# A change to a kernel

A Trainium2 kernel in raw Bass. Each change is traced through the code before it is run; then its result is given, and at the end why.

## The inputs

The reference program's inputs, by name, type and shape:

~~~text
L0_attn_hidden_states: float32 [1, 2048, 1024]
L0_attn_wq: float32 [1024, 1024]
L0_attn_bq: float32 [1024]
L0_attn_wk: float32 [1024, 1024]
L0_attn_bk: float32 [1024]
L0_attn_wv: float32 [1024, 1024]
L0_attn_bv: float32 [1024]
L0_attn_wl: float32 [1024, 1024]
L0_attn_bl: float32 [1024]
L0_ffn_w1: float32 [2752, 1024]
L0_ffn_w2: float32 [2752, 1024]
L0_ffn_w3: float32 [1024, 2752]
~~~

## The kernel

This version passes the check below. Parts that the changes do not touch are left out, as marked.

~~~python
from contextlib import ExitStack
import numpy as np
import concourse.bass as bass
from concourse import mybir
F32 = mybir.dt.float32
F16 = mybir.dt.float16
I32 = mybir.dt.int32
I8 = mybir.dt.int8
ALU = mybir.AluOpType
ACT = mybir.ActivationFunctionType
AX = mybir.AxisListType
ALL_MAX = bass.bass_isa.ReduceOp.max
P = 128
QUAD = 32
BANK = 512
# ... lines 16 to 25 left out
LEVELS = len(NF4) - 1
BOUNDS = (NF4[:-1] + NF4[1:]) * np.float32(0.5)
def strict_compare(bound):
# ... lines 29 to 31 left out
    for k in range(2000):
# ... lines 33 to 35 left out
        if best is None or off < best[0]:
# ... lines 37 to 42 left out
SIGN_RING = 5
class Count:
# ... lines 45 to 51 left out
    def wait(self, eng):
        eng.wait_ge(self.sem, self.base + self.off)
def layer(nc, x, wq, bq, wk, bk, wv, bv, w1, w2, w3, out):
    TOK, E = x.shape[-2:]
    FF = w1.shape[0]
    HD = QUAD
    HEADS = E // HD
    C = E // P
    T = TOK // P
    SB = TOK // BANK
    FT = FF // P
    REST = FF - FT * P
    NB = E // BLOCK
    HALVES = E // BANK
    GROUP = 2
    UNITS = 3 * (FT + 1)
    x_dram = x.rearrange("a s e -> (a s) e")
    x1_dram = nc.dram_tensor("x1", [TOK, E], F32).ap()
    x2_hi_dram = nc.dram_tensor("x2_hi_dram", [TOK, E], F16).ap()
    x2_lo_dram = nc.dram_tensor("x2_lo_dram", [TOK, E], F16).ap()
    with ExitStack() as whole:
        def sem(name):
            return whole.enter_context(nc.semaphore(name))
        def keep(name, shape, dt=F32):
            return whole.enter_context(nc.sbuf_tensor(name, shape, dt))
        bank = whole.enter_context(nc.psum_tensor("bank", [P, 8, BANK], F32))
# ... lines 78 to 80 left out
        absmax = keep("absmax", [P, FT + 1, 3, NB])
# ... lines 82 to 98 left out
        def both(attend_program, feed_program, eng):
            feed = feed_program(eng)
            attend_program(eng, feed)
# ... lines 102 to 119 left out
def attention(nc, g):
    C, T, E, NB, FT, REST, HEADS, HD, HALVES = (g[k] for k in "C T E NB FT REST HEADS HD HALVES".split())
    bank, ident, sem = g["bank"], g["ident"], g["sem"]
# ... lines 123 to 126 left out
    x_dram, x1_dram, x2_hi_dram, x2_lo_dram = (g[k] for k in "x_dram x1_dram x2_hi_dram x2_lo_dram".split())
    w_qkv = [g["wq"], g["wk"], g["wv"]]
    b_qkv = [g["bq"], g["bk"], g["bv"]]
    w1, w2, w3 = g["w1"], g["w2"], g["w3"]
    seq = Count(dve_seq)
# ... lines 132 to 139 stand in the diff
        with nc.sbuf_tensor("w_raw0", [P, C, E], F32) as w_raw0:
            pass
        bias = sb("bias", [P, 3, E])
        x_nat = sb("x_nat", [P, 2, E])
        x_res = sb("x_res", [P, E])
        xT_hi = sb("xT_hi", [P, 2, C, P], F16)
        xT_lo = sb("xT_lo", [P, 2, C, P], F16)
# ... lines 147 to 172 left out
        def moments(dve, rows, part, mv, ve, ready):
            for h in range(2):
                last = nc.vector.bn_stats(part[:, h], rows[:, h * BANK:(h + 1) * BANK])
# ... lines 176 to 191 left out
        def turn(rows, done):
            for h in range(2):
                for c in range(4 * h, 4 * h + 4):
                    last = nc.tensor.transpose(bank[:, TURN + h, (c % 4) * P:(c % 4 + 1) * P], rows[:, c * P:(c + 1) * P], ident[:])
                last.then_inc(done, 1)
        def split_hi(act, n, hi, turned, hi_done):
            for h in range(2):
                act.wait_ge(turned, 2 * n + h + 1)
                nc.scalar.activation(hi[:, 4 * h:4 * h + 4].rearrange("p c s -> p (c s)"), bank[:, TURN + h],
                                     ACT.Copy, scale=X_SCALE).then_inc(hi_done, 1)
        def split_lo(dve, n, lo, hi, hi_done, lo_done):
            for h in range(2):
                dve.wait_ge(hi_done, 2 * n + h + 1)
                nc.vector.scalar_tensor_tensor(lo[:, 4 * h:4 * h + 4].rearrange("p c s -> p (c s)"), bank[:, TURN + h], X_SCALE,
                                               hi[:, 4 * h:4 * h + 4].rearrange("p c s -> p (c s)"),
                                               ALU.mult, ALU.subtract).then_inc(lo_done, 1)
        RING = 4
        FILLS = C * 2
        PART = C // LOADS
# ... lines 211 to 213 left out
        with (nc.sbuf_tensor("w_raw1", [P, C, E], F32) as w_raw1, nc.sbuf_tensor("w_raw2", [P, C, E], F32) as w_raw2,
              nc.sbuf_tensor("part_max", [P, 3, LOADS], F32) as part_max,
              nc.sbuf_tensor("lo_abs", [P, E], F16) as lo_abs, nc.Block() as block):
            w_raw = [w_raw0, w_raw1, w_raw2]
            @block.sync
            def _(sp):
                for m in range(3):
                    rows = w_qkv[m].rearrange("(t p) d -> p t d", p=P)
                    for k in range(LOADS):
                        part = slice(k * PART, (k + 1) * PART)
# ... lines 224 to 227 left out
                for m in range(3):
                    sp.dma_start(bias[:, m], b_qkv[m].rearrange("(o n) -> o n", o=1).to_broadcast([P, E])).then_inc(bias_in, 16)
# ... lines 230 to 248 left out
            def _(dve):
# ... lines 250 to 256 left out
                def find_scale(m):
                    col = slice(m, m + 1)
# ... lines 259 to 268 left out
                for k in range(LOADS):
                    look(0, k)
                find_scale(0)
                for m in range(3):
                    dve.wait_ge(scale_set, m + 1)
# ... lines 274 to 280 stand in the diff
                        if m < 2 and f in LOOKS:
                            look(m + 1, LOOKS[f])
                        elif m < 2 and f == SCALE:
                            find_scale(m + 1)
                        elif m == 2 and f == STATS:
# ... lines 286 to 288 left out
                split_lo(dve, 0, xT_lo[:, 0], xT_hi[:, 0], x_hi_done, x_lo_done)
                dve.wait_ge(lo_looked, 3 * C)
                nc.vector.tensor_reduce(lo_sum[:, 0:1], lo_sums[:], AX.X, ALU.max).then_inc(lo_sum_ready, 1)
            @block.scalar
            def _(act):
                def look_at_lo(q):
# ... lines 295 to 301 stand in the diff
                    for f in range(FILLS):
# ... lines 303 to 309 stand in the diff
                split_hi(act, 0, xT_hi[:, 0], x_turned, x_hi_done)
                look_at_lo(3 * C - 1)
            @block.tensor
            def _(pe):
                pe.wait_ge(consts_set, 5 + LEVELS)
                for m in range(3):
                    for k in range(LOADS):
                        pe.wait_ge(w_in[m][k], 16)
                    for f in range(FILLS):
                        n = m * FILLS + f
                        c, half = f // 2, f % 2
                        if n >= RING:
                            pe.wait_ge(w_lo_done, n - RING + 1)
                        for j in range(BANK // P):
                            t = half * (BANK // P) + j
                            last = nc.tensor.transpose(bank[:, n % RING, j * P:(j + 1) * P],
# ... lines 326 to 329 left out
        x2_hi = sb("x2_hi", [P, C, P], F16)
        x2_lo = sb("x2_lo", [P, C, P], F16)
        qkv = sb("qkv", [P, 3, E])
# ... lines 333 to 338 left out
        flipped = sb("flipped", [P, E])
        ff_raw = sb("ff_raw", [P, E])
# ... lines 341 to 345 left out
        projected = sem("projected")
# ... lines 347 to 369 left out
        absmax_done = sem("absmax_done")
        PROJ_RING = 4
        mixing = bank[:, 4:6].rearrange("p b n -> p (b n)")
        scores = mixing.rearrange("p (t h) -> p t h", h=HEADS)
        context = mixing.rearrange("p (t d) -> p t d", d=HD)
        quadrants = [slice(a * QUAD, (a + 1) * QUAD) for a in range(P // QUAD)]
        LOOP = (T - 4) // 2
# ... lines 377 to 404 stand in the diff
                sp.wait_ge(absmax_done, j + 1)
                if m == 2:
                    sp.sem_inc(held, 1)
                if m < 2:
                    sp.dma_start(ff_raw[0:rows], (w1, w2)[m][bass.ds(first, rows), :]).then_inc(ff_in, 16)
                else:
                    sp.dma_start(ff_raw[:, 0:C * rows].rearrange("p (t h) -> p t h", t=C),
# ... lines 412 to 418 stand in the diff
                if normalize and not (it is None and n + 2 >= T):
                    sp.wait_ge(x_turned, 2 * n + 2)
                    load_x(sp, n + 2, u)
                for look in todo[:1]:
                    load_ff(*look)
                if end:
                    sp.wait_ge(res_done, n - 1)
                    sp.dma_start(x1_dram[bass.ds((n - 2) * P, P), :], x_res[:]).then_inc(x1_out, 16)
                for look in todo[1:4]:
                    load_ff(*look)
# ... lines 429 to 434 stand in the diff
                    sp.wait_ge(x2_lo_done, 2 * n)
# ... lines 436 to 442 stand in the diff
            sp.wait_ge(x1_out, 16 * T)
            sp.wait_ge(x2_out, 32 * (T + 1))
        def gpsimd(pool, feed):
            def step(n, u, it, project=True, normalize=True, attend=True, end=True, feed=None):
                if normalize:
                    inv_std(pool, n + 1)
                if end:
                    pool.wait_ge(ctx_ready, n - 1)
                    pool.wait_ge(res_in, 16 * (n - 1))
                    nc.gpsimd.tensor_tensor(x_res[:], x_res[:], flipped[:], ALU.add).then_inc(res_done, 1)
                    pool.wait_ge(var2_ready, n - 1)
                    nc.gpsimd.tensor_tensor(rstd2[:], var_eps2[:], power[:, 0:1], ALU.pow).then_inc(rstd2_ready, 1)
                if feed and attend:
                    next(feed)
# ... lines 457 to 463 stand in the diff
                i = 2 * m + h
                cols = slice(h * BANK, (h + 1) * BANK)
                dve.wait_ge(projected, 6 * n + i + 1)
                nc.vector.scalar_tensor_tensor(qkv[:, m, cols], bank[:, (6 * u + i) % PROJ_RING], un_scale[:, m:m + 1],
                                               bias[:, m, cols], ALU.mult, ALU.add).then_inc(evacuated, 1)
            def look_at(tile, m, j, rows):
                dve.wait_ge(ff_in, 16 * (j + 1))
                if m < 2:
                    part, blocks = slice(0, rows), NB
                else:
                    part, blocks = slice(0, P), C * rows // BLOCK
# ... lines 475 to 478 left out
                nc.vector.tensor_reduce(to, ff_raw[part, 0:blocks * BLOCK].rearrange("p (b e) -> p b e", e=BLOCK),
                                        AX.X, ALU.max, apply_absolute_value=True).then_inc(absmax_done, 1)
            def step(n, u, it, project=True, normalize=True, attend=True, end=True, feed=None):
                todo = looks(n, u, it)
# ... lines 483 to 485 left out
                if it is not None:
                    seq.at(before_loop + it * (2 * MARKS) + u * MARKS)
# ... lines 488 to 495 left out
                if attend:
# ... lines 497 to 499 left out
                                        qkv[:, 2].rearrange("p (h d) -> p d h", d=HD)).then_inc(v_ready, 1)
                if normalize:
                    norm_apply(dve, n + 1, 1 - u)
                look()
# ... lines 504 to 518 stand in the diff
                    seq.wait(dve)
                    nc.vector.tensor_tensor(probs[:], scores, row_max[:].unsqueeze(2).to_broadcast([P, QUAD, HEADS]),
                                            ALU.subtract).then_inc(centered, 1)
                    if feed:
                        next(feed)
# ... lines 524 to 528 left out
                if feed:
                    next(feed)
                if attend:
                    dve.wait_ge(exp_done, n)
                    if end:
                        dve.wait_ge(res_done, n - 1)
                    nc.vector.transpose(flipped[:].rearrange("p (t h) -> p t h", h=HEADS), probs[:]).then_inc(p_ready, 1)
                if normalize:
                    split_lo(dve, n + 1, xT_lo[:, 1 - u], xT_hi[:, 1 - u], x_hi_done, x_lo_done)
                if attend:
# ... lines 539 to 545 stand in the diff
                    if not (it is None and n == 0):
# ... lines 547 to 552 stand in the diff
                look()
                if project:
                    evacuate(n, u, 1, 1)
                    dve.wait_ge(evacuated, 6 * n + 4)
                    nc.vector.transpose(kT[:].rearrange("p t h -> p h t"),
# ... lines 558 to 568 stand in the diff
                    assert seq.off == MARKS
                    if u == 1:
                        seq.at(before_loop + LOOP * 2 * MARKS)
            before_loop = 3 * 4 + 2 * 2 + 2 + 5
            dve.sem_inc(absmax_done, 1)
# ... lines 574 to 577 left out
            dve.wait_ge(bias_in, 48)
            all_steps(dve, step, feed)
        def scalar(act, feed):
            def place(diag, compact, done):
                for rows in quadrants:
# ... lines 583 to 595 stand in the diff
                if attend:
                    act.wait_ge(p_ready, n)
# ... lines 598 to 603 stand in the diff
                if project:
                    act.wait_ge(q_ready, n + 1)
# ... lines 606 to 611 stand in the diff
            def project_one(n, u, it, m, with_lo, between=None):
                for h in range(2):
                    i = 2 * m + h
                    to = bank[:, (6 * u + i) % PROJ_RING]
                    cols = slice(h * BANK, (h + 1) * BANK)
                    if not (it is None and n == 0 and i < PROJ_RING):
# ... lines 618 to 627 stand in the diff
                        ins = nc.tensor.matmul(to, x, w, start=j == 0, stop=j == len(passes) - 1)
                        if j == len(passes) - 1:
                            ins.then_inc(projected, 1)
                        slot = h * len(passes) + j - skip
                        if between and slot >= 0:
                            between(slot * QUAD // slots, (slot + 1) * QUAD // slots)
            def step(n, u, it, project=True, normalize=True, attend=True, end=True, feed=None,
# ... lines 635 to 653 left out
                if project:
                    pe.wait_ge(x_lo_done, 2 * n + 2)
                    project_one(n, u, it, 0, with_lo, score if attend else None)
                elif attend:
                    score(0, QUAD)
                if normalize:
# ... lines 660 to 663 left out
                if project:
                    project_one(n, u, it, 1, with_lo)
                if end:
                    pe.wait_ge(normed2, n - 1)
                    if normalize:
                        pe.wait_ge(x_lo_done, 2 * (n + 2))
                    else:
                        pe.wait_ge(x2_lo_done, 2 * (n - 1))
                    turn(x_res[:], x2_turned)
                if project:
# ... lines 674 to 693 stand in the diff
    C, T, E, NB, FT, REST, SB, HALVES, GROUP, UNITS = (g[k] for k in "C T E NB FT REST SB HALVES GROUP UNITS".split())
    bank, ident, sem = g["bank"], g["ident"], g["sem"]
    absmax, compare_bias, power = (g[k] for k in "absmax compare_bias power".split())
    top, top_all, pow2, inv_pow2, w_scale, un_scale = (g[k] for k in "top top_all pow2 inv_pow2 w_scale un_scale".split())
    x1_dram, x2_hi_dram, x2_lo_dram, out = (g[k] for k in "x1_dram x2_hi_dram x2_lo_dram out".split())
# ... lines 699 to 701 left out
    ROUNDS = (FT + 1) // GROUP
    ST_BLOCK = BANK // P
    UNIT = ((0, 0), (1, 0), (0, 1), (1, 1), (2, 0), (2, 1), (0, 2), (1, 2), (0, 3))
    AHEAD = 3
    WINDOWS = 6
    STEP_STARTS = (0, 16, 32, 48, 64, 77, 6 * LEVELS)
    with ExitStack() as mine:
# ... lines 709 to 724 stand in the diff
        acc = sb("acc", [P, T, E])
        spare = codes[:, 1]
        squares = spare[:, 0:(FT + 1) * 2 * NB].rearrange("p (t m b) -> p t m b", m=2, b=NB)
        norms = spare[:, (FT + 1) * 2 * NB:][:, 0:(FT + 1) * 2].rearrange("p (t m) -> p t m", m=2)
        norm_prod = spare[:, (FT + 1) * 2 * (NB + 1):][:, 0:FT + 1]
# ... lines 730 to 758 left out
        def down_bank(st, h):
            return bank[:, (GATE, UP)[h]] if st % 2 == 0 else bank[:, DOWN + h]
        def rows_of(m, size):
            return (size, E) if m < 2 else (P, C * size)
        def per_block(table, r, v, size):
            m, ahead = UNIT[v]
            rows, cols = rows_of(m, size)
# ... lines 766 to 769 left out
            return part.unsqueeze(2).to_broadcast([rows, cols // BLOCK, BLOCK])
        def rounds(eng, body):
            with eng.Fori(0, ROUNDS - 2) as r:
                body(r, FULL)
            body(ROUNDS - 2, (P, P, P, REST))
            body(ROUNDS - 1, (P, REST, 0, 0))
# ... lines 776 to 780 left out
        FULL = (P, P, P, P)
        first_units = [[(v, k) for k in range(LEVELS)] for v in range(AHEAD)]
        def portion(steps, i, n):
            return steps[i * len(steps) // n:(i + 1) * len(steps) // n]
        def ring(v, k):
            return (LEVELS * v + k) % SIGN_RING
        def split_parts(w12T, w3T, m, par, h, size):
            if m == 1 and size < P:
                return (w12T[:, par, 0, 4 * h:4 * h + 4, size:2 * size],
                        bank[:, TURN + h].rearrange("p (c s) -> p c s", s=P)[:, :, 0:size])
            if m < 2:
                return (w12T[:, par, m, 4 * h:4 * h + 4, 0:size],
                        bank[:, TURN + h].rearrange("p (c s) -> p c s", s=P)[:, :, 0:size])
            return w3T[0:size, par, h * BANK:(h + 1) * BANK], bank[0:size, TURN + h]
        def sync(sp):
            def load(r, v, size):
                m, ahead = UNIT[v]
                rows, cols = rows_of(m, size)
# ... lines 799 to 804 left out
                if m < 2:
                    sp.dma_start(w_nat[0:rows, slot], (w1, w2)[m][bass.ds(first, rows), :]).then_inc(w_in[slot], 16)
                else:
                    sp.dma_start(w_nat[:, slot, 0:cols].rearrange("p (t h) -> p t h", t=C),
# ... lines 809 to 812 left out
                        load(r, AHEAD + w, size_of(AHEAD + w, sizes))
            def load_tokens(b):
                tiles = slice(b * ST_BLOCK, (b + 1) * ST_BLOCK)
                for part, dram in ((x2T_hi, x2_hi_dram), (x2T_lo, x2_lo_dram)):
                    sp.dma_start(part[:, tiles].rearrange("p t c s -> p t (c s)"),
# ... lines 818 to 823 stand in the diff
            yield
            for b in range(1, SB):
                load_tokens(b)
            rounds(sp, body)
            for st in range(T):
                sp.wait_ge(down_read[0], (ROUNDS - 1) * T + st + 3)
                sp.wait_ge(summed, (ROUNDS - 1) * T + st + 1 + 2)
                sp.dma_start(out_dram[st * P:(st + 1) * P, :], acc[:, st]).then_inc(stored, 16)
            sp.wait_ge(stored, 16 * T)
        def gpsimd(pool):
            def divide(r, v, size):
                m, _ = UNIT[v]
                rows, cols = rows_of(m, size)
                slot = v % 2
                pool.wait_ge(w_in[slot], (r * 3 + v // 2 + 1) * 16)
                part = w_nat[0:rows, slot, 0:cols].rearrange("p (b e) -> p b e", e=BLOCK)
                nc.gpsimd.tensor_tensor(part, part, per_block(inv_absmax, r, v, size), ALU.mult).then_inc(divided, 1)
            def times_absmax(r, v, size):
                rows, cols = rows_of(UNIT[v][0], size)
                pool.wait_ge(sign_used, (r * 6 + v + 1) * LEVELS + SIGN_RING)
                part = codes[0:rows, v % 2, 0:cols].rearrange("p (b e) -> p b e", e=BLOCK)
                nc.gpsimd.tensor_tensor(part, part, per_block(absmax, r, v, size), ALU.mult).then_inc(rounded, 1)
            def hidden_lo(r, p, sb_, rows):
                tile, par = r * 2 + p, sb_ % 2
                cols = slice(sb_ * BANK, (sb_ + 1) * BANK)
                pool.wait_ge(h_hi_done, tile * SB + sb_ + 1)
                nc.gpsimd.tensor_tensor(hT_lo[0:rows, p, cols], hidden[0:rows, par], hT_hi[0:rows, p, cols],
                                        ALU.subtract).then_inc(h_lo_done[par], 1)
            def add_down(r, st):
                pool.wait_ge(acc_in, 16 * SB)
                pool.wait_ge(down_read[1], r * T + st + 3)
                nc.gpsimd.tensor_tensor(acc[:, st, BANK:], acc[:, st, BANK:], down_part[:, st % 2], ALU.add).then_inc(summed, 1)
            def body(r, sizes):
                for w in range(WINDOWS):
# ... lines 858 to 867 left out
                    else:
                        for i in range(T // 2):
                            add_down(r, (w - 4) * (T // 2) + i)
# ... lines 871 to 873 left out
            pool.wait_ge(inv_ready, 1)
            divide(0, 0, P)
            pool.wait_ge(ff_max, 1)
            nc.gpsimd.partition_all_reduce(top_all[:], top[:], P, ALL_MAX).then_inc(ff_max_all, 1)
# ... lines 878 to 883 stand in the diff
            for v in range(1, AHEAD):
                divide(0, v + 1, P)
                times_absmax(0, v, P)
            pool.wait_ge(inv_ready, 2)
            rounds(pool, body)
        def scalar(act):
            def compare(r, steps, sizes):
                for v, k in steps:
                    size = size_of(v, sizes)
                    rows, cols = rows_of(UNIT[v][0], size)
                    unit = r * 6 + v
                    if k == 0:
                        act.wait_ge(divided, unit + 1)
                    act.wait_ge(sign_used, unit * LEVELS + k + 1)
                    nc.scalar.activation(signs[0:rows, ring(v, k), 0:cols], w_nat[0:rows, v % 2, 0:cols], ACT.Sign,
                                         scale=COMPARE[k][0], bias=compare_bias[0:rows, k:k + 1]).then_inc(sign_set, 1)
            def turned_hi(r, v, size):
                m, ahead = UNIT[v]
                par = ahead % 2
                for h in range(HALVES):
                    act.wait_ge(w_turned, (r * 6 + v) * HALVES + h + 1)
                    dst, src = split_parts(w12T_hi, w3T_hi, m, par, h, size)
                    nc.scalar.activation(dst, src, ACT.Copy).then_inc(w_hi_done, 1)
            def silu(r, p, sb_, rows):
# ... lines 908 to 910 left out
                nc.scalar.activation(hidden[0:rows, par], bank[0:rows, GATE + par], ACT.Silu,
                                     scale=un_scale[0:rows, 0:1]).then_inc(silu_done, 1)
            def hidden_hi(r, p, sb_, rows):
                tile, par = r * 2 + p, sb_ % 2
                act.wait_ge(hidden_done[par], tile * 2 + sb_ // 2 + 2)
                nc.scalar.activation(hT_hi[0:rows, p, sb_ * BANK:(sb_ + 1) * BANK], hidden[0:rows, par], ACT.Copy).then_inc(h_hi_done, 1)
            def drain(r, st):
                act.wait_ge(down_done[1], r * T + st + 1)
                act.wait_ge(summed, r * T + st + 1)
                nc.scalar.activation(down_part[:, st % 2], down_bank(st, 1), ACT.Copy,
                                     scale=un_scale[:, 2:3]).then_inc(down_read[1], 1)
            def body(r, sizes):
                for w in range(WINDOWS):
                    v = AHEAD + w
                    steps, turn = steps_of(w, sizes), size_of(v - 1, sizes)
                    if w < 4:
                        compare(r, portion(steps, 0, 4), sizes)
                        if w > 0:
                            hidden_hi(r, (w - 1) // 2, (w - 1) % 2 * 2 + 1, sizes[(w - 1) // 2])
                        compare(r, portion(steps, 1, 4), sizes)
# ... lines 931 to 933 left out
                        compare(r, portion(steps, 2, 4), sizes)
                        hidden_hi(r, w // 2, w % 2 * 2, sizes[w // 2])
                        compare(r, portion(steps, 3, 4), sizes)
                        silu(r, w // 2, w % 2 * 2 + 1, sizes[w // 2])
                        continue
                    tiles = T // 2
                    for i in range(tiles):
                        compare(r, portion(steps, i, tiles), sizes)
                        if w == 4 and i == 1:
                            hidden_hi(r, 1, SB - 1, sizes[1])
# ... lines 944 to 954 stand in the diff
            compare(0, first_units[1][10:], FULL)
            turned_hi(0, 1, P)
            compare(0, first_units[2], FULL)
            for b in range(SB):
                tiles = slice(b * ST_BLOCK, (b + 1) * ST_BLOCK)
                act.dma_start(acc[:, tiles], x1_dram.rearrange("(t p) e -> p t e", p=P)[:, tiles]).then_inc(acc_in, 16)
            rounds(act, body)
        def vector(dve):
            V = nc.vector
            def sum_steps(r, steps, sizes):
                for v, k in steps:
                    rows, cols = rows_of(UNIT[v][0], size_of(v, sizes))
                    unit = r * 6 + v
                    total = codes[0:rows, v % 2, 0:cols]
                    dve.wait_ge(sign_set, unit * LEVELS + k + 1)
                    part = signs[0:rows, ring(v, k), 0:cols]
                    if k == 0 and v >= 2:
                        dve.wait_ge(w_turned, (unit - 1) * HALVES)
                    for h, (done, credit) in enumerate(((left_sum, 0), (sign_used, SIGN_RING))):
                        half = slice(h * cols // 2, (h + 1) * cols // 2)
                        if k == 0:
                            V.tensor_scalar(total[:, half], part[:, half], HALF_STEP[0], None, ALU.mult).then_inc(done, 1)
                        else:
                            dve.wait_ge(done, unit * LEVELS + credit + k)
                            V.scalar_tensor_tensor(total[:, half], part[:, half], HALF_STEP[k], total[:, half],
                                                   ALU.mult, ALU.add).then_inc(done, 1)
# ... lines 981 to 988 left out
            def hidden_value(r, p, sb_, rows):
# ... lines 990 to 992 left out
                    dve.wait_ge(up_done, tile * SB + sb_ + 1)
                up = bank[0:rows, UP + par] if rows == P else bank[rows:2 * rows, GATE + par]
                V.scalar_tensor_tensor(hidden[0:rows, par], up, un_scale[0:rows, 1:2], hidden[0:rows, par],
                                       ALU.mult, ALU.mult).then_inc(hidden_done[par], 1)
# ... lines 997 to 1003 stand in the diff
                    then(V.tensor_reduce(top[:, m:m + 1], absmax[:, :, m], AX.XY, ALU.max))
                then(V.tensor_tensor(squares, absmax[:, :, 0:2], absmax[:, :, 0:2], ALU.mult))
# ... lines 1006 to 1013 stand in the diff
                then(V.reciprocal(inv_pow2[:], pow2[:]))
                then(V.tensor_scalar(w_scale[:, 0:3], inv_pow2[:, 0:3], 2.0 ** 14, None, ALU.mult))
# ... lines 1016 to 1021 stand in the diff
            def add_down(r, st):
                dve.wait_ge(acc_in, 16 * SB)
                dve.wait_ge(down_done[0], r * T + st + 1)
                V.scalar_tensor_tensor(acc[:, st, 0:BANK], down_bank(st, 0), un_scale[:, 2:3], acc[:, st, 0:BANK],
                                       ALU.mult, ALU.add).then_inc(down_read[0], 1)
            def body(r, sizes):
                for w in range(WINDOWS):
                    v = AHEAD + w
                    steps, turn = steps_of(w, sizes), size_of(v - 1, sizes)
                    if w < 4:
                        sum_steps(r, portion(steps, 0, 2), sizes)
# ... lines 1033 to 1035 left out
                        sum_steps(r, portion(steps, 1, 2), sizes)
                        hidden_value(r, w // 2, w % 2 * 2 + 1, sizes[w // 2])
                        continue
                    tiles = T // 2
                    for i in range(tiles):
                        add_down(r, (w - 4) * tiles + i)
# ... lines 1042 to 1047 stand in the diff
                dve.sem_inc(h_lo_done[i], 1)
# ... lines 1049 to 1068 stand in the diff
            rounds(dve, body)
        def tensor(pe):
            def turn(r, v, size):
                m, _ = UNIT[v]
                unit, slot = r * 6 + v, v % 2
                pe.wait_ge(rounded, unit + 1)
                pe.wait_ge(w_lo_done, unit * HALVES)
                for h in range(HALVES):
                    for c in range(4 * h, 4 * h + 4):
                        if m < 2:
                            last = nc.tensor.transpose(bank[:, TURN + h, c % 4 * P:c % 4 * P + size],
                                                       codes[0:size, slot, c * P:(c + 1) * P], ident[0:size, 0:size])
                        else:
                            last = nc.tensor.transpose(bank[0:size, TURN + h, c % 4 * P:(c % 4 + 1) * P],
                                                       codes[:, slot, c * size:(c + 1) * size], ident[:])
                    last.then_inc(w_turned, 1)
            def gate_up(r, p, sb_, rows):
                tile, par = r * 2 + p, sb_ % 2
                toks = slice(sb_ * ST_BLOCK, (sb_ + 1) * ST_BLOCK)
                pe.wait_ge(x2_in[sb_], 32)
                pe.wait_ge(hidden_done[par], tile * 2 + sb_ // 2 + 1)
                if p == 0 and sb_ == 0:
                    for h in range(HALVES):
                        pe.wait_ge(down_read[h], r * T + 1)
# ... lines 1093 to 1096 left out
                for m, to, done, outs in products:
# ... lines 1098 to 1100 left out
                    dst = bank[0:outs, to + par]
                    for c in range(C):
                        hi, lo = w12T_hi[:, p, m, c, 0:outs], w12T_lo[:, p, m, c, 0:outs]
                        nc.tensor.matmul(dst, hi, x2T_hi[:, toks, c], start=c == 0, stop=False)
                        nc.tensor.matmul(dst, hi, x2T_lo[:, toks, c], start=False, stop=False)
                        last = nc.tensor.matmul(dst, lo, x2T_hi[:, toks, c], start=False, stop=c == C - 1)
                    last.then_inc(done, 1)
            def down(r, st, rows):
                toks = slice(st * P, (st + 1) * P)
# ... lines 1110 to 1114 left out
                for h in range(HALVES):
                    cols = slice(h * BANK, (h + 1) * BANK)
                    pe.wait_ge(down_read[h], r * T + st + 1)
                    for p in range(GROUP):
                        k = slice(0, rows[p])
                        dst = down_bank(st, h)
                        nc.tensor.matmul(dst, hT_hi[k, p, toks], w3T_hi[k, p, cols], start=p == 0, stop=False)
                        nc.tensor.matmul(dst, hT_hi[k, p, toks], w3T_lo[k, p, cols], start=False, stop=False)
                        last = nc.tensor.matmul(dst, hT_lo[k, p, toks], w3T_hi[k, p, cols], start=False, stop=p == GROUP - 1)
                    last.then_inc(down_done[h], 1)
            def body(r, sizes):
                for w in range(WINDOWS):
# ... lines 1127 to 1136 left out
                    for i in range(T // 2):
                        down(r, (w - 4) * (T // 2) + i, sizes[0:GROUP])
                        if i == T // 4 - 1 and size:
# ... lines 1140 to 1142 left out
            yield
# ... lines 1144 to 1148 left out
def kernel(**inputs):
# ... lines 1150 to 1153 left out
    for name in _INS:
        a = np.ascontiguousarray(inputs[name])
        arrays[f"in_{name}"] = a
        args.append(nc.dram_tensor(f"in_{name}", a.shape, mybir.dt.from_np(a.dtype), kind="ExternalInput").ap())
# ... lines 1158 to 1162 left out
~~~

## The check

Each version is built for the chip and then run in the instruction-level simulator with its race detector on. The run must end, and the outputs must be finite and agree with the reference within bounds. A version can fail by a data race, a semaphore race, a deadlock, NaN or inf, wrong values, a read of memory that it has not written, or a refusal by the build. The simulator fills memory that was never written with NaN and refuses most reads of bytes that still belong to an earlier tile.

## Change 1, to the kernel above

~~~diff
--- before.py
+++ after.py
@@ -132,8 +132,8 @@
     with ExitStack() as mine:
         def sb(name, shape, dt=F32):
             return mine.enter_context(nc.sbuf_tensor(name, shape, dt))
-        wT_hi = sb("wT_hi", [P, C, 3, E], F16)
-        wT_lo = sb("wT_lo", [P, C, 3, E], F16)
+        wT_hi = sb("wT_hi", [P, 3, C, E], F16)
+        wT_lo = sb("wT_lo", [P, 3, C, E], F16)
         LOADS = 8
         lo_sums = sb("lo_sums", [P, 3 * C])
         lo_sum = sb("lo_sum", [P, 2])
@@ -274,7 +274,7 @@
                     for f in range(FILLS):
                         n = m * FILLS + f
                         c, half = f // 2, f % 2
-                        dst = (slice(None), c, m, slice(half * BANK, half * BANK + BANK))
+                        dst = (slice(None), m, c, slice(half * BANK, half * BANK + BANK))
                         dve.wait_ge(w_hi_done, n + 1)
                         nc.vector.scalar_tensor_tensor(wT_lo[dst], bank[:, n % RING], w_scale[:, m:m + 1], wT_hi[dst],
                                                        ALU.mult, ALU.subtract).then_inc(w_lo_done, 1)
@@ -295,7 +295,7 @@
                     act.wait_ge(w_lo_done, 2 * q + 2)
                     if q > 0:
                         act.wait_ge(lo_looked, q)
-                    nc.scalar.activation(lo_abs[:], wT_lo[:, q % C, q // C], ACT.Abs,
+                    nc.scalar.activation(lo_abs[:], wT_lo[:, q // C, q % C], ACT.Abs,
                                          accum_out=lo_sums[:, q:q + 1]).then_inc(lo_looked, 1)
                 for m in range(3):
                     act.wait_ge(scale_set, m + 1)
@@ -303,7 +303,7 @@
                         n = m * FILLS + f
                         c, half = f // 2, f % 2
                         act.wait_ge(w_turned, n + 1)
-                        nc.scalar.activation(wT_hi[:, c, m, half * BANK:half * BANK + BANK], bank[:, n % RING],
+                        nc.scalar.activation(wT_hi[:, m, c, half * BANK:half * BANK + BANK], bank[:, n % RING],
                                              ACT.Copy, scale=w_scale[:, m:m + 1]).then_inc(w_hi_done, 1)
                         if half == 1 and n > 1:
                             look_at_lo(n // 2 - 1)
@@ -377,28 +377,28 @@
         MARKS = 7
         def all_steps(eng, step, feed):
             first_steps(step)
-            middle_steps(eng, step)
+            middle_steps(eng, step, feed)
             last_steps(step, feed)
         def first_steps(step):
             step(0, 0, None, attend=False, end=False)
             step(1, 1, None, end=False)
-        def middle_steps(eng, step):
+        def middle_steps(eng, step, feed):
             with eng.Fori(0, LOOP) as it:
                 for u in range(2):
                     step(it * 2 + 2 + u, u, it)
             step(T - 2, 0, None)
-            step(T - 1, 1, None, normalize=False)
+            step(T - 1, 1, None, normalize=False, feed=feed)
         def last_steps(step, feed):
             step(T, 0, None, project=False, normalize=False, feed=feed)
             step(T + 1, 1, None, project=False, normalize=False, attend=False, feed=feed)
-        IN_LOOP = (5, 4)
-        assert FT == 2 + 3 * LOOP + 1 and REST
+        IN_STEP = (5, 4)
+        assert FT == 3 + 3 * LOOP and REST
         def looks(n, u, it):
-            if it is not None:
-                places = [u * IN_LOOP[0] + k for k in range(IN_LOOP[u])]
-                return [(it * 3 + 2 + q // 3, q % 3, it * 9 + 6 + q, P) for q in places]
-            tile = {0: 0, 1: 1, T - 2: FT - 1, T - 1: FT}.get(n)
-            return [] if tile is None else [(tile, m, tile * 3 + m, P if tile < FT else REST) for m in range(3)]
+            if it is None and n > 1:
+                return [(FT, m, FT * 3 + m, REST) for m in range(3)] if n == T - 2 else []
+            before = 0 if it is None else it + 1
+            places = [u * IN_STEP[0] + k for k in range(IN_STEP[u])]
+            return [(before * 3 + q // 3, q % 3, before * 9 + q, P) for q in places]
         def sync(sp, feed):
             def load_ff(tile, m, j, rows):
                 first = tile * P
@@ -412,7 +412,7 @@
                                  w3.rearrange("(t p) h -> p t h", p=P)[:, :, bass.ds(first, rows)]).then_inc(ff_in, 16)
             def step(n, u, it, project=True, normalize=True, attend=True, end=True, feed=None):
                 todo = looks(n, u, it)
-                if feed and attend:
+                if feed and attend and not project:
                     sp.wait_ge(projected, 6 * n)
                     sp.wait_ge(evacuated, 6 * n)
                     next(feed)
@@ -429,6 +429,9 @@
                 if end and attend:
                     sp.wait_ge(x2_turned, 2 * (n - 1))
                     load_res(sp, n - 1)
+                if feed and project:
+                    sp.wait_ge(projected, 6 * n + 2)
+                    next(feed)
                 for look in todo[4:]:
                     load_ff(*look)
                 if end:
@@ -436,7 +439,7 @@
                     sp.sem_inc(held, 1)
                     for dram, part in ((x2_hi_dram, x2_hi), (x2_lo_dram, x2_lo)):
                         sp.dma_start(dram[bass.ds((n - 2) * P, P), :], part[:].rearrange("p c s -> p (c s)")).then_inc(x2_out, 16)
-                if feed and attend:
+                if feed and attend and not project:
                     next(feed)
             sp.sem_inc(x2_out, 32)
             all_steps(sp, step, feed)
@@ -457,7 +460,7 @@
             pool.memset(q_diag[:], 0.0).then_inc(diag_zero, 1)
             pool.memset(p_diag[:], 0.0).then_inc(diag_zero, 1)
             first_steps(step)
-            middle_steps(pool, step)
+            middle_steps(pool, step, feed)
             last_steps(step, feed)
         def vector(dve, feed):
             def evacuate(n, u, m, h):
@@ -504,15 +507,16 @@
                 if end:
                     dve.wait_ge(res_done, n - 1)
                     moments(dve, x_res[:], stats2, mean_var2, var_eps2, var2_ready)
-                if feed and attend:
-                    dve.wait_ge(absmax_done, 3 * FT + 3 + 1)
-                if feed:
+                if feed and not project:
                     next(feed)
                 if project:
                     evacuate(n, u, 0, 0)
                 look()
                 if project:
                     evacuate(n, u, 0, 1)
+                if feed and project:
+                    dve.wait_ge(absmax_done, 3 * FT + 3 + 1)
+                    next(feed)
                 if attend:
                     dve.wait_ge(scores_done, n)
                     seq.mark(nc.vector.tensor_reduce(row_max[:], scores, AX.X, ALU.max))
@@ -539,7 +543,7 @@
                     seq.mark(nc.vector.tensor_reduce(row_sum[:], probs[:], AX.X, ALU.add))
                     seq.wait(dve)
                     seq.mark(nc.vector.reciprocal(inv_sum[:], row_sum[:]))
-                    if feed:
+                    if feed and not project:
                         next(feed)
                 if project:
                     dve.wait_ge(evacuated, 6 * n + 2)
@@ -547,6 +551,8 @@
                         dve.wait_ge(q_placed, n)
                     nc.vector.transpose(qT[:].rearrange("p t h -> p h t"),
                                         qkv[:, 0].rearrange("p (h d) -> p h d", d=HD)).then_inc(q_ready, 1)
+                if feed and project:
+                    next(feed)
                 look()
                 if project:
                     evacuate(n, u, 1, 0)
@@ -558,11 +564,11 @@
                                         qkv[:, 1].rearrange("p (h d) -> p h d", d=HD)).then_inc(k_ready, 1)
                 if end:
                     split_lo(dve, n - 2, x2_lo, x2_hi, x2_hi_done, x2_lo_done)
-                if feed and attend:
-                    next(feed)
                 look()
                 if project:
                     evacuate(n, u, 2, 0)
+                if feed and attend:
+                    next(feed)
                 if it is not None or n + 2 < T:
                     norm_stats(dve, n + 2, u, n // 2 + 2 if it is None else it + 3)
                 if it is not None:
@@ -583,13 +589,13 @@
                     last = nc.scalar.activation(diag[rows, :, rows], compact[rows].rearrange("p (t h) -> p t h", h=HEADS), ACT.Copy)
                 last.then_inc(done, 1)
             def step(n, u, it, project=True, normalize=True, attend=True, end=True, feed=None):
-                if feed:
+                if feed and not project:
                     next(feed)
                 if attend:
                     act.wait_ge(centered, n)
                     flat = probs[:].rearrange("p t h -> p (t h)")
                     nc.scalar.activation(flat, flat, ACT.Exp, scale=float(1 / np.sqrt(np.float32(HD)))).then_inc(exp_done, 1)
-                if feed and attend:
+                if feed and attend and not project:
                     next(feed)
                 if normalize:
                     split_hi(act, n + 1, xT_hi[:, 1 - u], x_turned, x_hi_done)
@@ -598,6 +604,8 @@
                     if end:
                         act.wait_ge(context_done, n - 1)
                     place(p_diag, flipped[:], p_placed)
+                if feed and project:
+                    next(feed)
                 if end:
                     act.wait_ge(x2_out, 32 * (n - 1))
                     split_hi(act, n - 2, x2_hi, x2_turned, x2_hi_done)
@@ -606,6 +614,8 @@
                     if attend:
                         act.wait_ge(scores_done, n)
                     place(q_diag, qT[:].rearrange("p t h -> p (t h)"), q_placed)
+                if feed and project:
+                    next(feed)
             act.wait_ge(diag_zero, 2)
             all_steps(act, step, feed)
         def tensor(pe, feed):
@@ -618,10 +628,10 @@
                         pe.wait_ge(evacuated, 6 * n + i + 1 - PROJ_RING)
                     passes = []
                     for c in range(C):
-                        passes.append((xT_hi[:, u, c], wT_hi[:, c, m, cols]))
+                        passes.append((xT_hi[:, u, c], wT_hi[:, m, c, cols]))
                         if with_lo:
-                            passes.append((xT_hi[:, u, c], wT_lo[:, c, m, cols]))
-                        passes.append((xT_lo[:, u, c], wT_hi[:, c, m, cols]))
+                            passes.append((xT_hi[:, u, c], wT_lo[:, m, c, cols]))
+                        passes.append((xT_lo[:, u, c], wT_hi[:, m, c, cols]))
                     skip = len(passes) * 2 // 3 if with_lo else len(passes) // 2
                     slots = 2 * len(passes) - skip
                     for j, (x, w) in enumerate(passes):
@@ -674,20 +684,20 @@
                     project_one(n, u, it, 2, with_lo, mix if attend else None)
                 elif attend:
                     mix(0, QUAD)
-                if feed:
+                if feed and not project:
                     pe.wait_ge(x2_lo_done, 2 * n)
-                if feed and attend:
-                    next(feed)
+                    if attend:
+                        next(feed)
             def step_with_lo(n, u, it, **parts):
                 step(n, u, it, with_lo=True, **parts)
             pe.wait_ge(lo_known, 1)
             has_lo = pe.value_load(lo_sum[0:1, 1:2].bitcast(I32))
             with pe.If(has_lo != 0):
                 first_steps(step_with_lo)
-                middle_steps(pe, step_with_lo)
+                middle_steps(pe, step_with_lo, feed)
             with pe.Else():
                 first_steps(step)
-                middle_steps(pe, step)
+                middle_steps(pe, step, feed)
             last_steps(step, feed)
         return sync, gpsimd, vector, scalar, tensor
 def feed_forward(nc, g):
@@ -709,16 +719,16 @@
         def sb(name, shape, dt=F32):
             return mine.enter_context(nc.sbuf_tensor(name, shape, dt))
         inv_absmax = sb("inv_absmax", [P, FT + 1, 3, NB])
+        codes = sb("codes", [P, 2, E])
         w12T_hi = sb("w12T_hi", [P, 2, 2, C, P], F16)
         w12T_lo = sb("w12T_lo", [P, 2, 2, C, P], F16)
         w3T_hi = sb("w3T_hi", [P, 2, E], F16)
         w3T_lo = sb("w3T_lo", [P, 2, E], F16)
         hT_hi = sb("hT_hi", [P, 2, SB * BANK], F16)
+        hidden = sb("hidden", [P, 2, BANK])
+        w_nat = sb("w_nat", [P, 2, E])
+        signs = sb("signs", [P, SIGN_RING, E], I8)
         hT_lo = sb("hT_lo", [P, 2, SB * BANK], F16)
-        w_nat = sb("w_nat", [P, 2, E])
-        codes = sb("codes", [P, 2, E])
-        signs = sb("signs", [P, SIGN_RING, E], I8)
-        hidden = sb("hidden", [P, 2, BANK])
         down_part = sb("down_part", [P, 2, BANK])
         x2T_hi = sb("x2T_hi", [P, T, C, P], F16)
         x2T_lo = sb("x2T_lo", [P, T, C, P], F16)
@@ -818,6 +828,7 @@
                                  dram.rearrange("(t p) f -> p t f", p=P)[:, tiles]).then_inc(x2_in[b], 16)
             for v in range(2):
                 load(0, v, P)
+            yield
             load_tokens(0)
             yield
             load(0, 2, P)
@@ -878,6 +889,7 @@
             pool.wait_ge(ff_floor, 1)
             nc.gpsimd.tensor_tensor(top_all[:, 3:4], pow2[:, 3:4], power[:, 1:2], ALU.pow).then_inc(ff_root, 1)
             divide(0, 1, P)
+            yield
             pool.wait_ge(scaled, 1)
             times_absmax(0, 0, P)
             yield
@@ -944,11 +956,15 @@
                         drain(r, (w - 4) * tiles + i)
                         if i == tiles // 2 - 1 and turn:
                             turned_hi(r, v - 1, turn)
-            compare(0, first_units[0][:3], FULL)
-            yield
-            compare(0, first_units[0][3:5], FULL)
-            yield
-            compare(0, first_units[0][5:], FULL)
+            compare(0, first_units[0][:2], FULL)
+            yield
+            compare(0, first_units[0][2:8], FULL)
+            yield
+            compare(0, first_units[0][8:10], FULL)
+            yield
+            compare(0, first_units[0][10:12], FULL)
+            yield
+            compare(0, first_units[0][12:], FULL)
             compare(0, first_units[1][:10], FULL)
             turned_hi(0, 0, P)
             yield
@@ -997,7 +1013,7 @@
             def then(ins):
                 seq.mark(ins)
                 seq.wait(dve)
-            def set_scales():
+            def look_at_scales():
                 then(V.tensor_scalar(inv_absmax[:], absmax[:], TINY, None, ALU.max))
                 V.reciprocal(inv_absmax[:, 0:2], inv_absmax[:, 0:2]).then_inc(inv_ready, 1)
                 for m in range(3):
@@ -1006,8 +1022,10 @@
                 then(V.tensor_reduce(norms, squares, AX.X, ALU.add))
                 then(V.tensor_tensor(norm_prod, norms[:, :, 0], norms[:, :, 1], ALU.mult))
                 V.tensor_reduce(top[:, 3:4], norm_prod, AX.X, ALU.max).then_inc(ff_max, 1)
+            def floor_scales():
                 dve.wait_ge(ff_max_all, 1)
                 V.tensor_scalar(pow2[:], top_all[:], TINY, None, ALU.max).then_inc(ff_floor, 1)
+            def set_scales():
                 dve.wait_ge(ff_root, 1)
                 then(V.tensor_copy(pow2[:, 3:4], top_all[:, 3:4]))
                 then(V.tensor_scalar(pow2[:].bitcast(I32), pow2[:].bitcast(I32), EXPONENT_BITS, None, ALU.bitwise_and))
@@ -1016,6 +1034,7 @@
                 for m in range(3):
                     last = V.tensor_scalar(absmax[:, :, m], absmax[:, :, m], w_scale[:, m:m + 1], None, ALU.mult)
                 last.then_inc(scaled, 1)
+            def set_un_scales():
                 then(V.tensor_scalar(un_scale[:, 0:2], pow2[:, 0:2], 2.0 ** -14 / X_SCALE, None, ALU.mult))
                 then(V.tensor_scalar(un_scale[:, 1:2], un_scale[:, 1:2], inv_pow2[:, 3:4], 2.0 ** -2, ALU.mult, ALU.mult))
                 then(V.tensor_scalar(un_scale[:, 2:3], pow2[:, 2:3], pow2[:, 3:4], 2.0 ** (2 - 14), ALU.mult, ALU.mult))
@@ -1042,6 +1061,10 @@
                         sum_steps(r, portion(steps, i, tiles), sizes)
                         if i == tiles // 2 - 1 and turn:
                             turned_lo(r, v - 1, turn)
+            look_at_scales()
+            yield
+            floor_scales()
+            yield
             set_scales()
             for i in range(2):
                 dve.sem_inc(hidden_done[i], 1)
@@ -1049,20 +1072,26 @@
                 dve.sem_inc(down_read[i], 2)
             dve.sem_inc(sign_used, SIGN_RING)
             yield
-            sum_steps(0, first_units[0][:3], FULL)
-            yield
-            yield
-            sum_steps(0, first_units[0][3:9], FULL)
-            yield
-            sum_steps(0, first_units[0][9:], FULL)
-            sum_steps(0, first_units[1][:5], FULL)
+            sum_steps(0, first_units[0][:2], FULL)
+            yield
+            sum_steps(0, first_units[0][2:8], FULL)
+            yield
+            set_un_scales()
+            sum_steps(0, first_units[0][8:10], FULL)
+            yield
+            sum_steps(0, first_units[0][10:12], FULL)
+            yield
+            yield
+            sum_steps(0, first_units[0][12:], FULL)
+            sum_steps(0, first_units[1][:2], FULL)
+            yield
+            sum_steps(0, first_units[1][2:10], FULL)
             yield
             turned_lo(0, 0, P)
-            sum_steps(0, first_units[1][5:8], FULL)
-            yield
-            sum_steps(0, first_units[1][8:10], FULL)
-            yield
-            sum_steps(0, first_units[1][10:], FULL)
+            sum_steps(0, first_units[1][10:13], FULL)
+            yield
+            sum_steps(0, first_units[1][13:], FULL)
+            yield
             turned_lo(0, 1, P)
             sum_steps(0, first_units[2], FULL)
             V.reciprocal(inv_absmax[:, 2:], inv_absmax[:, 2:]).then_inc(inv_ready, 1)
~~~

### Trace

1. The diff, in order.
   - `wT_hi`/`wT_lo` go from [P, C, 3, E] to [P, 3, C, E]. The DVE fill, `look_at_lo`, the ACT fill and the PE passes are re-indexed.
   - `middle_steps` takes `feed`, and step T-1 gets it.
   - `looks` spreads the absmax tiles as 5 and 4 per step, starting at step 0.
   - SP, DVE, ACT and PE move or add `next(feed)` calls, some under `project`, some under `not project`.
   - Feed-forward SBUF order changes: `codes`, `hidden`, `w_nat` and `signs` move.
   - SP and Pool gain a yield. ACT's compares and DVE's scale and sum segments are recut.

2. Layout. The writers use `[:, m, c, ...]`, `look_at_lo` uses `[:, q // C, q % C]` with q = m*C + c, and the matmuls read `[:, m, c, cols]`. All agree, and the partition stays in dim 0. Closed.

3. Looks. The code uses E = 1024 (8 chunks, 2 halves). The printed LOOP is (T-4)//2. With T = 16, LOOP = 6 and the assert wants FT = 21. Step 0 gives j 0..4 and step 1 gives 5..8. The first loop trip has before = 1, j 9..17, tiles 3..5. The last trip has before = 6, j 54..62, tiles 18..20. Step T-2 gives tile 21, j 63..65, REST rows. All 66 are named once. DVE needs five `look()` calls in an even step, and five are printed.

4. Does the early feed overwrite weights still in use? One m of `wT_hi` is 8*1024*2 = 16384 B. From the common base, with BLOCK taken as 64 (its line is left out), `inv_absmax` is 22*3*16*4 = 4224 B and `codes` ends at 12416, inside m = 0. Then come w12T 8192+8192, w3T 4096+4096, hT_hi 8192 and `hidden` 4096, reaching 49280. `w_nat` ends at 57472 and `signs` at 62592, inside `wT_lo` m = 0 (49152..65536). SP waits `projected >= 6n+2` before loading `w_nat`. DVE starts its scales after `evacuate(n,u,0,1)`, which waits for the same value. The Trainium skill's TensorE page states that matmuls complete in program order, so both halves of m = 0 have been read. Closed.

5. Calls against segments on DVE.
   - Step T-1: after evacuate(0,1), after `centered`, at the later bare `if feed`, after `q_ready`, and after evacuate(2,0). That is calls 1 to 5.
   - Step T: the `not project` call, after `centered`, bare, after the reciprocal, and the `feed and attend` call. That is calls 6 to 10.
   - Step T+1: the `not project` call and the bare one. That is calls 11 and 12.
   - Segments: 1 look_at_scales, 2 floor, 3 set_scales, 4 u0[:2], 5 u0[2:8], 6 set_un_scales and u0[8:10], 7 u0[10:12], 8 empty, 9 u0[12:] and u1[:2], 10 u1[2:10], 11 turned_lo(0,0) and u1[10:13], 12 u1[13:].
   - Twelve yields match twelve calls. The old version had 7 yields and 7 calls, so the left-out lines hide no call.

6. The same on ACT. Step T-1 has calls 1 (after `place(p_diag)`) and 2 (at the end). Step T has 3 and 4. Step T+1 has only call 5, at the top, because the second call needs `attend`. Segments: u0[:2]; u0[2:8]; u0[8:10]; u0[10:12]; then u0[12:], u1[:10] and turned_hi(0,0). `u1[10:]` follows the fifth yield, so it is issued only after ACT's whole step T+1.

7. Early waits at T-1. Pool waits `inv_ready`, `w_in[0]` and `ff_max`, which DVE segment 1 and SP provide. It releases `ff_max_all` for segment 2 and `ff_root` for segment 3. ACT's u0[:2] needs `divided` 1 and `sign_used` 2, and DVE adds SIGN_RING = 5 in segment 3. DVE's segment 4 needs `sign_set` 2, which ACT supplies after `p_placed`. ACT's u0[2:8] needs `sign_used` up to 8, meaning 3 sums. Segments 4 and 5 supply them while they consume. This closes.

8. Step T. Segment 9 needs `sign_set` = 15+2 = 17, with LEVELS = 15 from STEP_STARTS ending at 6*LEVELS after 77 and NF4's 16 codes. ACT issues 17 in its fifth segment at the top of T+1. To get there ACT needs `p_ready` T, given before DVE call 9, and `x2_turned` for the older tile. Segment 10 needs 15+10 = 25, and the fifth segment ends at exactly 25. PE's first feed segment waits `x2_lo_done` 2T, which DVE gives between calls 9 and 10. Pool's `times_absmax(0,0)` needs `sign_used` 20, meaning 15 sums, which segment 9 completes. These close too.

9. Step T+1. DVE runs `moments` and then call 11: `turned_lo(0, 0, P)` and `sum_steps(0, first_units[1][10:13], FULL)`. The first k is 10, and the line `dve.wait_ge(sign_set, unit * LEVELS + k + 1)` asks for 15+10+1 = 26. Each compare adds 1, and ACT has issued 15+10 = 25. The 26th belongs to `compare(0, first_units[1][10:], FULL)`. Can ACT reach it? Its step T+1 still has `split_hi(act, n - 2, x2_hi, x2_turned, x2_hi_done)`, which waits for the last tile's `x2_turned`.

10. Who gives that `x2_turned`? PE's `turn(x_res[:], x2_turned)` in step T+1, after `pe.wait_ge(normed2, n - 1)`, that is T. The norm of this tile needs this step's mean and variance: `var2_ready` comes from `moments`, Pool answers with `rstd2`, and only then can DVE normalise `x_res`. The diff shows call 11 directly after `moments`, so the norm comes later on DVE's own queue. The line setting `normed2` is left out. A count reached without the norm would make the printed wait meaningless.

11. Could an earlier version have had the same cycle? Its DVE calls in T+1 were u1[5:8] and u1[8:10], reaching `sign_set` 25 at most, and u1[10:] came after the step. The new cut asks for 26 to 28 in call 11 and up to 30 in call 12, while ACT's cut at u1[:10] is unchanged. The cycle is DVE on `sign_set` 26, ACT on `x2_turned`, PE on `normed2`, and back to DVE.

12. Weighing. The reused memory is guarded by `projected >= 6n+2`, and the layout and tile counts agree. The cycle of steps 9 and 10 follows from queue order alone and holds on every schedule. The forecast is a hang in step T+1 of attention, with DVE waiting for a sign that ACT issues too late.

Verdict before the run: it deadlocks (chance of passing: 5 in 100).

### Result

The version deadlocked.

~~~text
DeadlockException: Deadlock detected!
simulate(): machine quiescent with 14 timeline(s) still parked — deadlock:
  Core 0: DVE waits for PL, PL waits for SP, SP waits for PE, PE waits for DVE.
  The program has branches, so an instruction said to be still to come may never run.
  Core 0: DVE is stuck at I-2234 (TensorScalarPtr, kernel.py:1027): ff_max_all (Sem176) is 0 and must be >= 1. PL I-1229 (PartitionAllReduce, kernel.py:888) would add 1, but comes 2 instructions after I-1227, where PL is stuck.
  Core 0: PL is stuck at I-1227 (TensorTensor, kernel.py:851): ffw_in0 (Sem185) is 0 and must be >= 16. SP I-985 (DMACopy, kernel.py:816) would add 16, but comes 1 instruction after I-983, where SP is stuck; 8 more instructions would add to it.
  Core 0: SP is stuck at I-983 (DMACopy, kernel.py:172): x2_turned (Sem167) is 26 and must be >= 28. PE I-8144 (Matmult, kernel.py:195) 
~~~

## Trying a fix

The hang comes earlier than step 9 of the trace. In step T-1, DVE's second call is `floor_scales`, waiting for `ff_max_all` 1. Pool must first pass `divide(0, 0, P)`, which needs `w_in[0]` 16. SP's added feed call stands behind `load_res(sp, n - 1)`, whose wait is `x2_turned` 28 = 2 * (15 - 1), where 26 is reached. PE's cut line concerns the missing `turn`, which waits for `normed2`; DVE likely sets that on the left-out lines after its second call. SP must load before that wait: `projected` 6n+2 already protects the memory and precedes `turn`. Steps 9 to 11 name a second cycle, `sign_set` 26 to 28 against ACT's 25. All of unit 1's compares fit in ACT's fifth segment: they need `sign_used` 30, that is 25 sums plus `SIGN_RING`, which DVE's segment 10 completes.

~~~diff
--- before.py
+++ after.py
@@ -427,10 +427,10 @@
                 for look in todo[1:4]:
                     load_ff(*look)
+                if feed and project:
+                    sp.wait_ge(projected, 6 * n + 2)
+                    next(feed)
                 if end and attend:
                     sp.wait_ge(x2_turned, 2 * (n - 1))
                     load_res(sp, n - 1)
-                if feed and project:
-                    sp.wait_ge(projected, 6 * n + 2)
-                    next(feed)
                 for look in todo[4:]:
                     load_ff(*look)
@@ -966,8 +966,7 @@
             yield
             compare(0, first_units[0][12:], FULL)
-            compare(0, first_units[1][:10], FULL)
+            compare(0, first_units[1], FULL)
             turned_hi(0, 0, P)
             yield
-            compare(0, first_units[1][10:], FULL)
             turned_hi(0, 1, P)
             compare(0, first_units[2], FULL)
~~~

SP now needs only `res_done` and `projected` 6n+2 before the first loads, and neither depends on `floor_scales`. Pool can answer DVE, and DVE can reach the norm. ACT issues 30 signs before its last `split_hi`, so segments 11 and 12 of DVE find theirs. ACT's fifth segment now waits for segment 10, which asks for only 25 signs and stands in step T. The left-out waits and the reused memory remain risks. Chance of passing: 77 in 100.

The patched version passed the check.

The pass confirms both hunks together; no run tested either hunk alone, and the patched version was not run on a chip. The first cures the ring without added waits. The second puts `turned_hi(0, 0, P)` behind five more compares. "SP must load before that wait" is too strong: DVE's `floor_scales` call could instead move past the norm. That norm's place is a guess at left-out lines.

## Why change 1 failed

The rule comes from the code: a queue stops at its first unmet wait, so a segment inserted behind a wait inherits it. Before the change, step T-1 got no feed, so these waits never met there.

The second cycle has the same rule: signs asked for before DVE's last norm have to be issued before the ACT wait that needs this norm.

The same semaphore waits would hang a chip.

The trace in hindsight. The forecast was right, but by a wrong cause.

Step 7 is false: "which DVE segment 1 and SP provide". In the failing order SP provides `w_in[0]` only after `x2_turned` reaches 28, and it stood at 26. So its "This closes." is false as well. SP's order inside step T-1 was never traced.

Step 12 is false: "a hang in step T+1 of attention". The run stopped in step T-1.

Steps 9 to 11 describe a second cycle. Their count holds, 26 asked and 25 issued, but the failing run never got there, and the cycle rests on the left-out `normed2` line. The patched version lacks it: ACT issues all of `first_units[1]` in its fifth segment, reaching 30. As this hunk and the first were run together, the pass does not show that the second cycle would have hung.

The result confirms the looks of step 3: DVE reached `floor_scales()`, so it had passed `dve.wait_ge(absmax_done, 3 * FT + 3 + 1)`, which with the initial increment of 1 needs all 66 looks.

To carry over. When interleaved work is pulled into an earlier step, check for each engine's inserted segment which waits stand before it on its own queue, and whether any of them needs, directly or through other engines, work that comes only after that segment.
